# A change to a kernel

A Trainium2 kernel in raw Bass. Each change is traced through the code before it is run; then its result is given, and at the end why.

## The inputs

The reference program's inputs, by name, type and shape:

~~~text
L0_attn_x: float32 [2, 1024, 256]
L0_attn_Wq: float32 [256, 256]
L0_attn_Wk: float32 [256, 256]
L0_attn_Wv: float32 [256, 256]
L0_attn_Wo: float32 [256, 256]
L0_ffn_w_gate_up: float32 [2048, 256]
L0_ffn_w_down: float32 [256, 1024]
L1_attn_Wq: float32 [2048, 256]
L1_attn_Wk: float32 [512, 256]
L1_attn_Wv: float32 [512, 256]
L1_attn_Wo: float32 [256, 2048]
L1_attn_Wkc: float32 [32, 128]
L1_attn_Wgslc: float32 [16, 256]
L1_attn_Wgswa: float32 [16, 256]
L1_ffn_w_gate: float32 [1024, 256]
L1_ffn_w_up: float32 [1024, 256]
L1_ffn_w_down: float32 [256, 1024]
L2_attn_W_in: float32 [256, 4640]
L2_attn_b_in: float32 [4640]
L2_attn_conv_w: float32 [2560, 4]
L2_attn_conv_b: float32 [2560]
L2_attn_A_log: float32 [32]
L2_attn_D_param: float32 [32]
L2_attn_dt_bias: float32 [32]
L2_attn_norm_w: float32 [2048]
L2_attn_W_out: float32 [2048, 256]
L2_attn_b_out: float32 [256]
L2_attn_mup_vector: float32 [4640]
L2_ffn_w1: float32 [704, 256]
L2_ffn_w2: float32 [704, 256]
L2_ffn_w3: float32 [256, 704]
L3_attn_Ws: float32 [256, 32]
L3_attn_Wa: float32 [256, 32]
L3_attn_Wo: float32 [256, 256]
L3_attn_bo: float32 [256]
L3_ffn_router_w: float32 [256, 16]
L3_ffn_W1: float32 [16, 256, 512]
L3_ffn_W2: float32 [16, 512, 256]
~~~

## The kernel

This version passes the check below. Parts that the changes do not touch are left out, as marked.

~~~python
import numpy as np
from contextlib import ExitStack
import concourse.bass as bass
from concourse import mybir
F32 = mybir.dt.float32
U32 = mybir.dt.uint32
I32 = mybir.dt.int32
F32R = mybir.dt.float32r
ALU = mybir.AluOpType
ACT = mybir.ActivationFunctionType
AX = mybir.AxisListType
T = 2048
NT = 16
D = 256
NEG = -1.0e30
X0, XNT0, CONST0, WA0, WF0, WK0, EX0, END = 0, 4096, 8192, 9216, 22224, 28672, 52000, 53200
EW0 = END - 14 * 2048
R0 = END - 24832
# ... lines 19 to 21 left out
        self.sem, self.base = sem, base
class Waits:
    def __init__(self, engine):
        self.engine, self.had = engine, {}
    def wait_ge(self, signal, n):
        n = n + signal.base if n > 0 else 0
        if n > self.had.get(signal.sem.name, 0):
            self.had[signal.sem.name] = n
            self.engine.wait_ge(signal.sem, n)
class Slots:
    def __init__(self, n):
        self.n, self.at, self.freed = n, -1, [None] * n
    def take(self, name, count):
        self.at = (self.at + 1) % self.n
        before, self.freed[self.at] = self.freed[self.at], (name, count)
# ... lines 37 to 47 left out
        self.n, self.at = 0, {}
    def add(self, *key):
        self.n += 1
        self.at[key] = self.n
class Net:
    def __init__(self, nc, ctx, ins, outs):
        self.nc, self.ctx, self.ins, self.outs = nc, ctx, ins, outs
        with nc.sbuf_tensor("whole", [128, END], F32) as self.whole:
            pass
        self.front = ctx.enter_context(nc.sbuf_tensor("front", [128, R0], F32))
        with nc.sbuf_tensor("back", [128, END - R0], F32) as self.back:
            pass
        self.rounded = ctx.enter_context(nc.sbuf_tensor("rounded", [128, END - R0], F32R))
        self.PS = ctx.enter_context(nc.psum_tensor("ps", [128, 8, 512], F32))
# ... lines 62 to 64 left out
        self.xg = nc.dram_tensor("xg", (SLOTS * 128, 258), F32, kind="Internal").ap()
# ... lines 66 to 68 left out
        self.ident = self.sb(CONST0, 128)
        self.mask = self.sb(CONST0 + 128, 128)
        self.ones = self.sb(CONST0 + 256, 128)
# ... lines 72 to 90 left out
    def sbr(self, at, *shape):
        return self.view(self.rounded, at - R0, shape)
    def sbw(self, at, *shape):
        return self.view(self.whole, at, shape)
    def sb(self, at, *shape):
        if at >= R0:
            return self.view(self.back, at - R0, shape)
        return self.view(self.front, at, shape)
# ... lines 99 to 128 left out
        self.net = net
# ... lines 130 to 150 left out
        self.net, self.arrived, self.groups = net, arrived, groups
# ... lines 152 to 156 left out
    def __init__(self, net, name, pairs, more=0):
        self.net, self.pairs, self.after = net, pairs, []
# ... lines 159 to 165 left out
class Norm(Stage):
    def __init__(self, net, XN=None, work=WK0, x=None, inside=False, last=6):
        self.net, self.XN, self.x, self.inside, self.last = net, XN, x, inside, last
        self.st = net.sb(work, 16, 6)
# ... lines 170 to 174 left out
        self.add = net.flag("n_eps", 4 if inside else 0)
# ... lines 176 to 183 left out
        at = (self.last if g == 3 else 6) if self.inside else 2 * (g % 2)
# ... lines 185 to 203 left out
    def dve_stats(self, e, w, g):
        X, four = self.net.X, slice(4 * g, 4 * g + 4)
# ... lines 206 to 231 left out
class Ffn(Stage):
    def __init__(self, net, Wgu, Wd, load, norm, work=WK0, side=None, leave=True):
        self.net, self.Wgu, self.Wd, self.load, self.norm, self.side = net, Wgu, Wd, load, norm, side
        self.tmp = [net.sb(work + 512 * i, 512) for i in range(3)]
        self.H = [net.sb(work + 1536 + 4096 * i, 8, 512) for i in range(2)]
# ... lines 237 to 254 left out
    def pe(self, e, w):
        PS, XNT = self.net.PS, self.net.XNT
        w.wait_ge(self.load.arrived, self.load.total)
        for step in self.order.steps:
            n = self.order.no[step]
            if step[0] == "up":
                _, tt, f = step
                tok = slice(tt * 512, tt * 512 + 512)
# ... lines 263 to 287 left out
        for step in self.order.steps:
# ... lines 289 to 295 left out
    def dve(self, e, w):
        X, PS = self.net.X, self.net.PS
        for step in self.order.steps:
# ... lines 299 to 324 left out
        self.net, self.h = net, heads
# ... lines 326 to 335 left out
        net, h = self.net, self.h
# ... lines 337 to 346 left out
class Heads0(Stage):
    def __init__(self, net):
        self.net = net
        sb, sbr = net.sb, net.sbr
# ... lines 351 to 362 left out
        self.low = [sb(WF0 + 4096 + 1024 * i, 1024) for i in range(2)]
        self.nm = [sb(net.misc + 32 * i, 2, 4, 4) for i in range(2)]
        at = WK0
        self.QS = net.view(net.rounded, at - R0, (8, 1024)).rearrange("p (s h) t -> p s h t", s=2)
        self.KS = net.view(net.rounded, at + 8192 - R0, (8, 1024)).rearrange("p (s h) t -> p s h t", s=2)
        self.high = [sbr(at + 16384 + 1024 * i, 1024) for i in range(2)]
# ... lines 369 to 386 left out
        self.pn, self.an, self.dn, self.gn = [{s: i + 1 for i, s in enumerate(s for s in o if s[0] not in self.OWN)}
                                              for o in self.orders]
        ring = Slots(3)
        self.slot = {}
        for step in p:
# ... lines 392 to 397 left out
        self.products = net.flag("a_products", len(self.pn))
        self.activations = net.flag("a_activations", len(self.an))
        self.results = net.flag("a_dve_results", len(self.dn))
        self.pooled = net.flag("a_pool_results", len(self.gn))
# ... lines 402 to 490 left out
        i, before = self.slot[key]
# ... lines 492 to 497 left out
    def bank(self, key):
        return self.net.PS[:, 5 + self.slot[key][0], :]
# ... lines 500 to 511 left out
    def pe(self, e, w):
        net, PS, XNT, P = self.net, self.net.PS, self.net.XNT, self.products
        for step in self.orders[0]:
# ... lines 515 to 517 left out
            elif kind == "proj":
# ... lines 519 to 523 left out
                tok = slice(k // 2 * 1024 + tt * 512, k // 2 * 1024 + tt * 512 + 512)
# ... lines 525 to 529 left out
            elif kind == "v":
# ... lines 531 to 534 left out
                tok = slice(b * 1024 + i * 128, b * 1024 + i * 128 + 128)
# ... lines 536 to 615 left out
    def act(self, e, w):
        PS, A = self.net.PS, self.activations
        for step in self.orders[1]:
# ... lines 619 to 672 left out
    def dve(self, e, w):
        D, X = self.results, self.net.X
        for step in self.orders[2]:
# ... lines 676 to 758 left out
        G = self.pooled
        for step in self.orders[3]:
# ... lines 761 to 788 left out
    def rows(self, z, h, x, o):
# ... lines 790 to 834 left out
class Heads1(Stage):
    def __init__(self, net):
        self.net = net
        sb = net.sb
# ... lines 839 to 848 left out
        self.G = sb(WK0 + 13312, 16, 16)
        self.sg = sb(WK0 + 13568, 512)
        work = WK0 + 13568
        self.P = [sb(work + 4096 * i, 4, 1024) for i in range(2)]
        self.PT = [sb(work + 8192 + 512 * i, 512) for i in range(3)]
        self.st = [sb(net.misc + 32 * i, 4, 8) for i in range(2)]
# ... lines 855 to 865 left out
        self.ffn, self.Wd, self.before = ffn, Wd, before
        self.units = [(G, qt) for G in range(8) for qt in range(8)]
        p, a, d, g = self.orders = [self.order(k) for k in ("pe", "act", "dve", "pool")]
        self.pn, self.an, self.dn, self.gn = [{s: i + 1 for i, s in enumerate(s for s in o if s[0] not in self.OWN)}
                                              for o in self.orders]
        ring = Slots(3)
        self.slot = {}
        for step in p:
# ... lines 874 to 885 left out
        self.products = net.flag("b_products", len(self.pn))
        self.activations = net.flag("b_activations", len(self.an))
        self.results = net.flag("b_dve_results", len(self.dn))
        self.pooled = net.flag("b_pool_results", len(self.gn))
# ... lines 890 to 925 left out
        for n, (G, qt) in enumerate(self.units):
# ... lines 927 to 947 left out
        for G in range(8):
# ... lines 949 to 969 left out
    def bank(self, key):
        return self.net.PS[:, 4 + self.slot[key][0], :]
    def take(self, w, key):
        before = self.slot[key][1]
# ... lines 974 to 989 left out
    def pe(self, e, w):
        net, PS, XNT, P = self.net, self.net.PS, self.net.XNT, self.products
# ... lines 992 to 995 left out
        for step in self.orders[0]:
# ... lines 997 to 1013 left out
            elif kind == "v":
# ... lines 1015 to 1018 left out
                tok = slice(b * 1024 + i * 128, b * 1024 + i * 128 + 128)
# ... lines 1020 to 1022 left out
            elif kind == "proj":
                _, G, tt, h = step
                b, g = G // 4, G % 4
                tok = slice(b * 1024 + tt * 512, b * 1024 + tt * 512 + 512)
                c = (g * 4 + h) * 128
                o = self.take(w, step)
                for k in range(2):
                    W = self.Wk[:, k, g * 128:g * 128 + 128] if h < 0 else self.Wq[:, k, c:c + 128]
# ... lines 1031 to 1070 left out
    def act(self, e, w):
        PS, A = self.net.PS, self.activations
        for step in self.orders[1]:
# ... lines 1074 to 1109 left out
    def dve(self, e, w):
        X, D = self.net.X, self.results
        for step in self.orders[2]:
# ... lines 1113 to 1177 left out
    def pool(self, e, w):
        S = self.pooled
        for step in self.orders[3]:
# ... lines 1181 to 1188 left out
            elif kind == "rope":
# ... lines 1190 to 1192 left out
                e.tensor_scalar(dst, dst, self.scale, 1.0, ALU.mult, ALU.mult).then_inc(S.sem, 1)
            elif kind == "end":
# ... lines 1195 to 1197 left out
                e.tensor_scalar(self.P[n % 2][:, h, :nk], self.P[n % 2][:, h, :nk], self.st[n % 2][:, 3, h:h + 1], 1.0,
                                ALU.mult, ALU.mult).then_inc(S.sem, 1)
# ... lines 1200 to 1202 left out
class Clear(Stage):
    def __init__(self, net):
        self.net = net
# ... lines 1206 to 1214 left out
    def sp(self, e, w):
        xg = self.net.xg
        w.wait_ge(self.blank, 3)
        for c in range(2):
            e.dma_start(xg[:, 128 * c:128 * c + 128].rearrange("(a p) c -> p a c", p=128),
                        self.zero.unsqueeze(1).broadcast_to([128, SLOTS, 128])).then_inc(self.done.sem, 16)
        e.dma_start(xg[:, 256:258].rearrange("(a p) c -> p a c", p=128), self.spare).then_inc(self.done.sem, 16)
class Mamba(Stage):
    def __init__(self, net):
        self.net = net
        sb, m = net.sb, net.misc
# ... lines 1226 to 1233 stand in the diff
        self.mup, self.bin, self.cw, self.cb, self.Dv, self.nw = (v[:, 0:36], v[:, 36:72], v[:, 72:152], v[:, 152:172],
                                                                  v[:, 172:188], v[:, 188:204])
        self.bm = sb(m + 204, 36)
        self.dv = sb(m + 240, 4, 32)
        self.bout = sb(WK0 + 21520, 256)
        self.BC = sb(WK0, 4, 1024)
        self.BT = sb(WK0 + 4096, 8, 256)
        self.RAW = sb(WK0 + 6144, 2, 1032)
        self.XC = [sb(WA0 + 13376, 2, 1024), sb(WK0 + 8208, 2, 1024)]
        self.sq = [sb(WA0 + 16960 + 512 * i, 512) for i in range(2)]
        self.rs = [sb(EX0 + 1024 + 8 * i, 8) for i in range(2)]
# ... lines 1245 to 1259 stand in the diff
        self.late = Load(net, "w_attn_out", [(self.Wout, "l2_wout")])
class MambaSteps:
    def __init__(self, net, mem):
        self.net, self.m = net, mem
# ... lines 1264 to 1267 left out
        self.lin = s("d_lin", 4)
        self.exp = s("d_exp", 2)
        self.chain = s("d_chain", 15)
# ... lines 1271 to 1282 stand in the diff
        w.wait_ge(m.load.arrived, m.load.total)
        for k in range(2):
            for j in range(4):
# ... lines 1286 to 1289 left out
        for i in range(4):
            t = e.transpose(net.PS[:, 7, i * 128:i * 128 + 128], self.wide[:, i * 128:i * 128 + 128], net.ident)
        t.then_inc(self.back.sem, 1)
    def pe_piece(self, e, w, n):
        net, j = self.net, n - 14
# ... lines 1295 to 1301 stand in the diff
    def act_begin(self, e, w):
        w.wait_ge(self.mm, 1)
        e.activation(self.wide, self.net.PS[:, 6, :], ACT.Copy).then_inc(self.held.sem, 1)
    def act_piece(self, e, w, n):
# ... lines 1306 to 1309 left out
            e.activation(m.dv[:, 3, :], m.dv[:, 3, :], ACT.Exp).then_inc(self.exp.sem, 1)
        elif n == 13:
            w.wait_ge(self.a_in, 1)
# ... lines 1313 to 1321 stand in the diff
                e.activation(m.Wout[:, k, :], m.Wout[:, k, :], ACT.Copy, scale=m.nw[:, k:k + 1])
    def dve_begin(self, e, w):
        net, m, W, c = self.net, self.m, self.W, self.lin
        wide = lambda r: m.dv[:, r:r + 1, :].broadcast_to([128, 16, 32])
# ... lines 1326 to 1338 left out
    def dve_piece(self, e, w, n):
        net, m, W, R, c = self.net, self.m, self.W, self.rows, self.chain
# ... lines 1341 to 1366 left out
            w.wait_ge(self.exp, 2)
            e.tensor_tensor(W[1], m.dt, wide(3), ALU.mult).then_inc(self.a_in.sem, 1)
# ... lines 1369 to 1407 stand in the diff
            "dve": {"stats": (17.0, 18.0, 32.6, 33.6), "rows": (32.0, 32.1, 33.2, 34.0)},
            "pool": {"root": (17.5, 18.5, 32.7, 33.7)}}
    def __init__(self, net, mem, norm, clear):
        self.net, self.m, self.norm, self.clear = net, mem, norm, clear
# ... lines 1412 to 1418 left out
        self.orders = {"pe": p, "act": a, "dve": d, "pool": g}
        self.raws = [s[1:3] for s in p if s[0] == "raw" and s[3] == 0]
        self.raw = {r: i for i, r in enumerate(self.raws)}
        beside = [k for kinds in self.NORM.values() for k in kinds]
        self.pn, self.an, self.dn, self.gn = [{s: i + 1 for i, s in enumerate(s for s in o if s[0] not in beside)}
                                              for o in (p, a, d, g)]
        ring_a, ring_b = Slots(2), Slots(3)
        self.slot = {}
        for step in p:
# ... lines 1428 to 1433 left out
        self.products = net.flag("m_products", len(self.pn))
        self.activations = net.flag("m_activations", len(self.an))
        self.results = net.flag("m_dve_results", len(self.dn))
        self.pooled = net.flag("m_pool_results", len(self.gn))
        self.crep = [net.flag("m_crep%d" % i, 64 * 16) for i in range(2)]
        self.blank = net.flag("m_blank", 1)
    A, B, S, Y = (0, 1), (2, 3, 4), 7, (5, 6)
    def order(self, engine):
        at, steps = self.AT[engine], []
# ... lines 1443 to 1468 left out
    @staticmethod
    def where(n):
# ... lines 1471 to 1484 stand in the diff
    def taps(self, b, i):
        m = self.m
        return m.BC[:, i - 16, :] if i > 15 else m.XC[(i // 2) % 2][:, i % 2, :]
    def take(self, w, key, banks):
        i, before = self.slot[key]
# ... lines 1490 to 1496 left out
    def bank(self, key, banks):
        return self.net.PS[:, banks[self.slot[key][0]], :]
# ... lines 1499 to 1509 stand in the diff
                p = self.take(w, step, self.A)
                tok = slice(b * 1024 + tt * 512, b * 1024 + tt * 512 + 512)
                for k in range(2):
                    t = e.matmul(p, m.Win[:, k, col:col + 128], XNT[:, k, tok], start=(k == 0), stop=(k == 1))
                t.then_inc(P.sem, 1)
            elif kind == "bt":
                _, q, r = step
                p = self.take(w, step, self.B)
                w.wait_ge(self.activations, self.an["silu", q // 2, 16 + q % 2])
                for c in range(4):
                    t = e.transpose(p[:, c * 128:c * 128 + 128],
# ... lines 1521 to 1530 stand in the diff
                w.wait_ge(self.activations, self.an["silu", b, 2 * g + 1])
                for i in range(4):
                    c = c4 * 512 + (2 * step[2] + i // 2) * 128
                    t = e.transpose(p[:, i * 128:i * 128 + 128], m.XC[g % 2][:, i % 2, c:c + 128], ident)
# ... lines 1535 to 1551 stand in the diff
                p = self.take(w, step, self.A)
                for k in range(2):
                    t = e.matmul(p, m.Win[:, k, col:col + 128], XNT[:, k, tok], start=(k == 0), stop=(k == 1))
                t.then_inc(P.sem, 1)
            elif kind == "st":
                w.wait_ge(self.results, self.dn["bd", n])
# ... lines 1558 to 1570 stand in the diff
                w.wait_ge(self.pooled, self.gn["cb", n])
                w.wait_ge(self.results, self.dn["xd", n, 0])
                w.wait_ge(self.results, self.dn["xd", n, 1])
                if n > 0:
                    w.wait_ge(self.results, self.dn["end", n - 1, 0])
# ... lines 1576 to 1598 stand in the diff
                        t = e.matmul(net.PS[r, self.Y[h // 2], v], H[q, :], m.CP[q, o], start=False, stop=True,
                                     skip_group_check=True)
                t.then_inc(P.sem, 1)
            elif kind == "var":
                p = self.take(w, step, self.A)
                w.wait_ge(self.pooled, self.gn["square", n])
# ... lines 1605 to 1608 left out
            elif kind == "out":
                p = self.take(w, step, self.A)
                w.wait_ge(self.pooled, self.gn["gate", n, 0])
                w.wait_ge(self.pooled, self.gn["gate", n, 1])
                for j in range(2):
                    c = c4 * 512 + (2 * step[2] + j) * 128
                    for k in range(2):
                        t = e.matmul(p[:, j * 256:j * 256 + 256], m.Y[:, k, c:c + 128], m.Wout[:, 2 * g + k, :],
                                     start=(k == 0), stop=(k == 1))
# ... lines 1618 to 1624 stand in the diff
        for step in self.orders["act"]:
            kind, n = step[:2]
            if kind == "raw":
# ... lines 1628 to 1633 left out
                e.activation(m.RAW[:, r % 2, 3 + tt * 512:3 + tt * 512 + 512], self.bank(step, self.A),
                             ACT.Identity, scale=m.mup[:, tile:tile + 1],
                             bias=m.bm[:, tile:tile + 1]).then_inc(A.sem, 1)
            elif kind == "silu":
# ... lines 1638 to 1640 left out
                e.activation(dst, dst, ACT.Silu, bias=m.cb[:, i:i + 1]).then_inc(A.sem, 1)
            elif kind == "bt":
                _, q, r = step
                w.wait_ge(self.products, self.pn[step])
                if q > 1:
                    w.wait_ge(self.results, self.dn["bd", 8 * q - 9])
                e.activation(m.BT[:, 4 * r:4 * r + 4, q % 2 * 128:q % 2 * 128 + 128],
                             self.bank(step, self.B).rearrange("p (a b) -> p a b", a=4), ACT.Copy).then_inc(A.sem, 1)
            elif kind == "cb":
                w.wait_ge(self.products, self.pn[step])
# ... lines 1651 to 1657 stand in the diff
                w.wait_ge(self.products, self.pn[step])
                if n > 0:
                    w.wait_ge(self.pooled, self.gn["gate", n - 1, s])
                e.activation(m.Z[s], self.bank(step, self.A), ACT.Silu, scale=m.mup[:, tile:tile + 1],
                             bias=m.bm[:, tile:tile + 1]).then_inc(A.sem, 1)
            elif kind == "square":
                s = step[2]
                c4 = n % 2
                w.wait_ge(self.pooled, self.gn["gate", n, s])
                if n > 0:
                    w.wait_ge(self.products, self.pn["var", n - 1])
                    w.wait_ge(self.pooled, self.gn["square", n - 1])
                e.activation(m.sq[s], m.Y[:, s, c4 * 512:c4 * 512 + 512], ACT.Square).then_inc(A.sem, 1)
            elif kind == "mean":
                w.wait_ge(self.products, self.pn["var", n])
                if n > 1:
                    w.wait_ge(A, self.an["out", n - 2, 0])
                    w.wait_ge(A, self.an["out", n - 2, 1])
                e.activation(m.rs[n % 2], self.bank(("var", n), self.A)[:, 0:8], ACT.Identity, scale=1.0 / 256.0,
                             bias=net.eps).then_inc(A.sem, 1)
            elif kind == "out":
# ... lines 1679 to 1681 left out
                w.wait_ge(self.pooled, self.gn["mean", n])
                if n > 0:
                    w.wait_ge(self.pooled, self.gn["out", n - 1, r])
# ... lines 1685 to 1687 left out
                t.then_inc(A.sem, 1)
            elif kind == "xnt":
                self.wait_read(w)
# ... lines 1691 to 1697 stand in the diff
            half = slice(c4 * 512, c4 * 512 + 512)
            four = slice(c4 * 4, c4 * 4 + 4)
            if kind == "tap":
                _, b, i, k = step
                dst = self.taps(b, i)
                if k == 1:
                    w.wait_ge(self.pooled, self.gn["raw", b, i])
                else:
                    w.wait_ge(D, self.dn["tap", b, i, k - 1])
                e.scalar_tensor_tensor(dst, m.RAW[:, self.raw[b, i] % 2, k:k + 1024], m.cw[:, i * 4 + k:i * 4 + k + 1],
                                       dst, ALU.mult, ALU.add).then_inc(D.sem, 1)
            elif kind == "scan":
# ... lines 1710 to 1723 stand in the diff
                                    [128, 2, 4, 64]), ALU.mult).then_inc(D.sem, 1)
            elif kind == "cp":
                p = self.bank(step, self.B)
# ... lines 1727 to 1765 stand in the diff
                tile = 2 * g + s
                w.wait_ge(self.products, self.pn["across", n])
# ... lines 1768 to 1770 left out
                e.scalar_tensor_tensor(m.Y[:, s, half], m.XC[g % 2][:, s, half], m.Dv[:, tile:tile + 1],
                                       net.PS[:, self.Y[s], :], ALU.mult, ALU.add).then_inc(D.sem, 1)
            elif kind == "stats":
                half = (14, 15, 30, 31)[n]
                w.wait_ge(self.clear.done, 48)
                w.wait_ge(self.pooled, self.gn["out", half, 0])
                w.wait_ge(self.pooled, self.gn["out", half, 1])
# ... lines 1778 to 1781 left out
    def pool(self, e, w):
        net, m, G = self.net, self.m, self.pooled
        e.memset(m.RAW[:, :, 0:3], 0.0).then_inc(self.blank.sem, 1)
        for step in self.orders["pool"]:
            kind, n = step[:2]
            if kind == "raw":
                _, b, i = step
                w.wait_ge(self.blank, 1)
                w.wait_ge(self.activations, self.an["raw", b, i, 0])
                w.wait_ge(self.activations, self.an["raw", b, i, 1])
                if i > 15:
                    q = 2 * b + i % 2
                    if q > 1:
                        w.wait_ge(self.products, self.pn["cb", 8 * q - 9])
                        w.wait_ge(self.results, self.dn["cp", 8 * q - 9])
                else:
                    before = b * 8 + i // 2 - 2
                    if before >= 0:
                        w.wait_ge(self.results, self.dn["end", 2 * before + 1, i % 2])
                e.tensor_scalar(self.taps(b, i), m.RAW[:, self.raw[b, i] % 2, 0:1024], m.cw[:, i * 4:i * 4 + 1], 1.0,
                                ALU.mult, ALU.mult).then_inc(G.sem, 1)
            elif kind == "sel":
                u = n // 2
# ... lines 1805 to 1817 stand in the diff
                y = m.Y[:, s, n % 2 * 512:n % 2 * 512 + 512]
                w.wait_ge(self.results, self.dn["end", n, s])
                w.wait_ge(self.activations, self.an["gate", n, s])
                e.tensor_tensor(y, y, m.Z[s], ALU.mult).then_inc(G.sem, 1)
            elif kind == "square":
                w.wait_ge(self.activations, self.an["square", n, 0])
                w.wait_ge(self.activations, self.an["square", n, 1])
# ... lines 1825 to 1829 left out
            elif kind == "out":
                b, g, c4 = self.where(n)
                i = b * 8 + c4 * 4 + 2 * step[2]
                w.wait_ge(self.activations, self.an[step])
                if n > 1:
                    w.wait_ge(G, self.gn["out", n - 2, step[2]])
# ... lines 1836 to 1839 left out
    def sp(self, e, w):
        m = self.m
        for n in range(self.N):
            b, g, c4 = self.where(n)
# ... lines 1844 to 1846 left out
            if n > 1:
                w.wait_ge(self.results, self.dn["cp", n - 2])
# ... lines 1849 to 1851 left out
class Quantize:
    def __init__(self, net):
        self.net = net
# ... lines 1855 to 1861 left out
        self.st = net.sb(WA0 + 10816, 12)
# ... lines 1863 to 1867 left out
        self.low = net.flag("q_low", 3)
        self.high = net.flag("q_high", 3)
# ... lines 1870 to 1873 left out
    def dve_piece(self, e, w, n):
        st = self.st
# ... lines 1876 to 1886 left out
        elif n in (8, 16, 24):
            k = n // 8 - 1
            W, Q = self.all3[k]
# ... lines 1890 to 1895 left out
class Ternary(Stage):
    def __init__(self, net, mem, q, steps, before):
        self.net, self.m, self.q, self.steps, self.before = net, mem, q, steps, before
        at = R0 + 256
        self.XP = [net.sbr(at + 2048 * i, 2, 2, 512) for i in range(2)]
        self.H = [net.sbr(at + 4096 + 1024 * i, 2, 512) for i in range(9)]
        self.tmp = [net.sb(at + 13312 + 512 * i, 512) for i in range(3)]
        self.prod = [net.sb(at + 14848 + 512 * i, 512) for i in range(3)]
# ... lines 1904 to 1926 left out
    def rows(f):
        return 64 if f == 5 else 128
    def pe(self, e, w):
        PS, q, norm = self.net.PS, self.q, self.before.norm
        for step in self.order.steps:
# ... lines 1932 to 1967 left out
    def high(self, e, w, n):
# ... lines 1969 to 1974 left out
        for step in self.order.steps:
# ... lines 1976 to 1997 left out
    def dve(self, e, w):
        X, PS = self.net.X, self.net.PS
        for step in self.order.steps:
# ... lines 2001 to 2022 left out
        net = self.net
        for step in self.order.steps:
# ... lines 2025 to 2045 left out
        sb = net.sb
# ... lines 2047 to 2059 left out
        self.G = [sb(MW + 258 * i, 258) for i in range(3)] + [sb(P0 + 1024 + 258 * i, 258) for i in range(5)]
# ... lines 2061 to 2066 left out
    def __init__(self, net, first, last, signal=None):
        self.net, self.first, self.last = net, first, last
        self.arrived = signal or net.flag("w_experts", 32 * 16)
        self.after = []
# ... lines 2071 to 2079 left out
        self.net, self.first, self.arrived, self.router, self.attend = net, first, arrived, router, attend
# ... lines 2081 to 2089 left out
class Bias3(Stage):
    def __init__(self, net, mem):
        self.net, self.m = net, mem
        self.added = net.flag("b_added", 16)
    def pool(self, e, w):
        X = self.net.X
# ... lines 2096 to 2098 left out
class Router(Stage):
    def __init__(self, net, mem, clear):
        self.net, self.m, self.clear = net, mem, clear
        MW, sb = mem.MW, net.sb
# ... lines 2103 to 2106 left out
        self.both, self.S, self.before = (sb(MW + 1280 + 256 * i, 16, 16) for i in range(3))
# ... lines 2108 to 2161 left out
    def pe_count(self, e, w):
# ... lines 2163 to 2169 left out
        e.matmul(PS[:, 5, 256:272], net.ones, self.S[:, :, 15], start=True, stop=True,
                 skip_group_check=True).then_inc(self.cum.sem, 1)
# ... lines 2172 to 2295 left out
class Attend3(Stage):
    def __init__(self, net, mem, router, bias, experts, units):
        self.net, self.m, self.router, self.bias, self.units = net, mem, router, bias, units
        self.experts = experts
        N = len(units)
# ... lines 2301 to 2372 left out
    def end(self, i):
# ... lines 2374 to 2437 left out
    def act(self, e, w):
        PS, A = self.net.PS, self.activations
# ... lines 2440 to 2511 left out
class Experts(Stage):
    def __init__(self, net, mem, router, weights):
# ... lines 2514 to 2521 left out
        N = len(self.G)
# ... lines 2523 to 2529 left out
    def pe_turn(self, e, w, s):
        N = len(self.G)
# ... lines 2532 to 2610 left out
    def sp(self, e, w):
        xg, N, att = self.net.xg, len(self.G), self.attend
# ... lines 2613 to 2622 left out
class Combine(Stage):
# ... lines 2624 to 2629 left out
    def dve(self, e, w):
        X, Y = self.net.X, self.m.YT
# ... lines 2632 to 2652 left out
def stages(net):
# ... lines 2654 to 2678 left out
    scan = MambaScan(net, m, Norm(net, last.XN, CONST0 + 784, inside=True), clear)
# ... lines 2680 to 2788 left out
~~~

## The check

Each version is built for the chip and then run in the instruction-level simulator with its race detector on. The run must end, and the outputs must be finite and agree with the reference within bounds. A version can fail by a data race, a semaphore race, a deadlock, NaN or inf, wrong values, a read of memory that it has not written, or a refusal by the build. The simulator fills memory that was never written with NaN and refuses most reads of bytes that still belong to an earlier tile. The race detector takes semaphore waits and drains, with what follows from them, as order. Queue order serves between TensorE's matmuls and transposes, except in the row-tile case below; on another engine it does not order a compute instruction's write after an earlier compute instruction's read, whatever the distance. It also counts as data races, when nothing orders them, two engines on one PSUM bank and 32-partition quadrant, reads included; two matmuls from different row tiles of one tiling mode into one bank and quadrant; and two Pool instructions in which different Q7 cores both read or both write the same 16 partitions, the cores being counted from each operand's start partition. A wait on an engine's compute instruction covers its earlier compute instructions. Most reads of SBUF or PSUM bytes last written under another tensor's name are refused, padding included.

## Change 1, to the kernel above

~~~diff
--- before.py
+++ after.py
@@ -1226,8 +1226,7 @@
         self.Win = sb(WA0, 2, 4640)
         self.Wout = sb(WA0 + 9280, 16, 256)
         self.Crep = sb(WA0 + 15936, 1024)
-        self.sel = [net.sbr(R0 + 128 * i, 128) for i in range(2)]
-        self.ident4 = sb(EX0, 512)
+        self.ident8 = sb(EX0, 512)
         self.dt = sb(EX0 + 512, 16, 32)
         self.vec = sb(m, 204)
         v = self.vec
@@ -1245,15 +1244,18 @@
         self.mhalf = sb(EX0 + 1048, 8)
         self.pair = net.sbr(EX0 + 1056, 64)
         self.XD = sb(WK0 + 10256, 8, 256)
-        self.LT = sb(WK0 + 12304, 4, 8, 128)
+        self.LT = sb(WK0 + 12304, 2, 4, 256).rearrange("p c h (i t) -> p c h i t", i=4)
+        self.H = [sb(WK0 + 14352 + 64 * i, 64) for i in range(8)]
+        self.selA = [net.sbr(WK0 + 14864 + 512 * i, 4, 128) for i in range(2)]
+        self.selP = [net.sbr(WK0 + 15888 + 256 * i, 2, 128) for i in range(2)]
         self.Y = sb(WK0 + 16400, 2, 1024)
         self.CP = sb(WK0 + 18448, 1024)
-        self.R = net.sbr(WK0 + 19472, 2048)
+        self.Ra = net.sbr(WK0 + 19472, 1024)
+        self.Rp = net.sbr(WK0 + 20496, 1024)
         self.Z = [sb(WK0 + 21520 + 512 * i, 512) for i in range(2)]
         self.Bd = sb(WK0 + 22544, 4, 4, 32)
-        self.H = [sb(WK0 + 23056 + 64 * i, 64) for i in range(4)]
-        self.ach = sb(m + 368, 8)
-        self.CB = sb(WA0 + 15424, 512)
+        self.ach = sb(WK0 + 23056, 16)
+        self.CB = sb(WA0 + 15424, 256)
         self.O = [sb(WA0 + 17984 + 512 * i, 512) for i in range(2)]
         self.load = Load(net, "w_attn", [(self.Win, "l2_win"), (self.vec, "l2_vec"),
                                          (self.dv, "l2_dt"), (self.bout, "l2_bout")])
@@ -1271,12 +1273,12 @@
         self.a_in = s("d_a_in", 1)
         self.a = s("d_a", 1)
         self.turned = s("d_turned", 4)
-        self.r = s("d_rows", 4)
+        self.r = s("d_rows", 8)
         self.prod = s("d_products", 17)
         self.high = s("d_high", 4)
         self.W = [net.sb(WA0 + 13376 + 512 * i, 16, 32) for i in range(6)]
         self.wide = net.sb(WA0 + 13376 + 512 * 5, 512)
-        self.rows = net.sb(WA0 + 16448, 2048)
+        self.rows = net.sb(WA0 + 16448, 1024)
     def pe_begin(self, e, w):
         net, m = self.net, self.m
         p = net.PS[:, 6, :]
@@ -1295,7 +1297,7 @@
         if 0 <= j < 4:
             w.wait_ge(self.a, 1)
             w.wait_ge(self.lin, 1)
-            w.wait_ge(self.r, j - 1)
+            w.wait_ge(self.r, 2 * j - 2)
             for i in range(4):
                 t = e.transpose(net.PS[0:32, 6 + j % 2, i * 128:i * 128 + 128], self.W[1][:, j * 4 + i, :], net.ident)
             t.then_inc(self.turned.sem, 1)
@@ -1313,9 +1315,10 @@
             e.activation(W[1], W[1], ACT.Exp, scale=-1.0).then_inc(self.a.sem, 1)
         elif n in (20, 21):
             w.wait_ge(self.prod, 17)
-            for j in (2 * n - 40, 2 * n - 39):
+            high, q = ((m.Ra, slice(0, 64)), (m.Rp, slice(64, 128)))[n - 20]
+            for j in range(2):
                 o = slice(j * 512, j * 512 + 512)
-                e.activation(m.R[0:64, o], self.rows[0:64, o], ACT.Copy).then_inc(self.high.sem, 1)
+                e.activation(high[q, o], self.rows[q, o], ACT.Copy).then_inc(self.high.sem, 1)
         if 10 <= n < 18:
             w.wait_ge(m.late.arrived, 16)
             for k in (2 * n - 20, 2 * n - 19):
@@ -1369,39 +1372,44 @@
         elif 15 <= n < 19:
             j = n - 15
             w.wait_ge(self.turned, j + 1)
-            e.tensor_copy(R[0:32, j * 512:j * 512 + 512], net.PS[0:32, 6 + j % 2, :]).then_inc(self.r.sem, 1)
-            w.wait_ge(self.r, j + 1)
+            for s in range(2):
+                e.tensor_copy(R[32 * s:32 * s + 32, j * 256:j * 256 + 256].rearrange("p (i t) -> p i t", i=4),
+                              net.PS[0:32, 6 + j % 2, :].rearrange("p (i s t) -> p s i t", i=4, s=2)[:, s]).then_inc(
+                                  self.r.sem, 1)
+            w.wait_ge(self.r, 2 * j + 2)
             for i in range(4 * j, 4 * j + 4):
-                o = slice(i * 128, i * 128 + 128)
-                e.tensor_tensor_scan(R[32:64, o], R[0:32, o], net.ones[0:32, :], 1.0, ALU.mult,
+                o = slice(i * 64, i * 64 + 64)
+                e.tensor_tensor_scan(R[64:128, o], R[0:64, o], net.ones[0:64, 0:64], 1.0, ALU.mult,
                                      ALU.mult).then_inc(self.prod.sem, 1)
         elif n == 19:
             w.wait_ge(self.prod, 16)
-            e.memset(R[0:32, 0:2048:128], 0.0).then_inc(self.prod.sem, 1)
+            e.memset(R[0:64, 0:1024:64], 0.0).then_inc(self.prod.sem, 1)
         elif n in (22, 23):
             w.wait_ge(self.prod, 17)
-            for j in (2 * n - 44, 2 * n - 43):
+            rounded, high, low = ((m.Ra, slice(0, 64), slice(64, 128)), (m.Rp, slice(64, 128), slice(0, 64)))[n - 22]
+            for j in range(2):
                 o = slice(j * 512, j * 512 + 512)
-                w.wait_ge(self.high, j + 1)
-                e.tensor_tensor(m.R[64:128, o], R[0:64, o], m.R[0:64, o], ALU.subtract)
+                w.wait_ge(self.high, 2 * n - 44 + j + 1)
+                e.tensor_tensor(rounded[low, o], R[high, o], rounded[high, o], ALU.subtract)
     def pool_begin(self, e, w):
         m, ident = self.m, self.net.ident
         e.memset(m.mhalf, -0.5)
         e.tensor_tensor(m.pair, ident[:, 0:64], ident[:, 64:128], ALU.add)
-        for i in range(4):
-            e.tensor_copy(m.ident4[:, i * 128:i * 128 + 128], ident)
+        e.tensor_tensor(m.ident8.rearrange("p (a b) -> p a b", a=8),
+                        ident[:, 0:64].unsqueeze(1).broadcast_to([128, 8, 64]),
+                        ident[:, 64:128].unsqueeze(1).broadcast_to([128, 8, 64]), ALU.add)
 class MambaScan(Stage):
     N = 32
     AT = {
-        "pe": {"raw": (-2.5, -2), "scan": (-1.1, -1, -0.8, -0.6), "xd": (-0.75, -0.6), "cp": (-0.2,),
-             "cb": (-0.74,), "st": (0.05,), "within": (0.25,), "across": (0.6,), "gate": (0.15, 0.3), "var": (1.45,),
+        "pe": {"raw": (-2.5, -2), "scan": (-1.1, -0.8), "xd": (-0.75, -0.6), "cp": (-0.2,),
+             "cb": (-0.74,), "st": (0.05, 0.2), "within": (0.25, 0.35), "across": (0.6,), "gate": (0.15, 0.3), "var": (1.45,),
              "out": (1.85, 2.2)},
         "act": {"raw": (-2.45, -2), "silu": (-1.4, -1.2), "cb": (-0.5,), "gate": (0.15, 0.35),
              "square": (1.05, 1.1), "mean": (1.45,), "out": (1.95, 2.2)},
         "dve": {"tap1": (-1.8, -1.7), "tap2": (-1.8, -1.5), "tap3": (-1.8, -1.4),
-             "scan": (-1, -0.8, -0.65, -0.5), "xd": (-0.65, -0.4), "cp": (-0.25,), "bd": (-0.4,), "cb": (-0.4,),
-             "h": (0.2, 0.3, 0.3, 0.5), "end": (0.65, 0.7)},
-        "pool": {"raw": (-2.45, -2.2), "sel": (-1.1,), "cb": (-0.5,), "gate": (0.55, 0.6), "square": (1.15,),
+             "scan": (-1, -0.65), "xd": (-0.65, -0.4), "cp": (-0.25,), "bd": (-0.4,), "cb": (-0.4,),
+             "h": (0.2, 0.2, 0.3, 0.3, 0.3, 0.3, 0.5, 0.5), "end": (0.65, 0.7)},
+        "pool": {"raw": (-2.45, -2.2), "sel": (-2.3,), "cb": (-0.5,), "gate": (0.55, 0.6), "square": (1.15,),
              "mean": (1.42,), "out": (1.85, 2.35)},
     }
     NORM = {"pe": {"turn": (32.5, 32.6, 33.3, 34.2)}, "act": {"xnt": (32.6, 32.7, 33.4, 34.3)},
@@ -1471,14 +1479,14 @@
         return n // 16, n // 2 % 8, n % 2
     @staticmethod
     def last_chunk(n, i):
-        return n % 2 == 1 and i == 3
+        return n % 2 == 1 and i == 7
     @staticmethod
     def state(n, i):
-        return n // 2 * 7 + n % 2 * 4 + i
+        return n // 2 * 15 + n % 2 * 8 + i
     @staticmethod
     def reader(st):
-        c = st % 7 + 1
-        return st // 7 * 2 + c // 4
+        c = st % 15 + 1
+        return st // 15 * 2 + c // 8
     def wait_read(self, w):
         for s in range(2):
             w.wait_ge(self.products, self.pn["gate", self.N - 1, s])
@@ -1499,11 +1507,12 @@
     def pe(self, e, w):
         net, m, P = self.net, self.m, self.products
         ident, XNT = net.ident, net.XNT
-        S = net.PS[:, self.S, 0:256].rearrange("p (c d) -> p c d", c=4)
+        S = net.PS[:, self.S, :].rearrange("p (c d) -> p c d", c=8)
         for step in self.orders["pe"]:
             kind, n = step[:2]
             b, g, c4 = self.where(n)
             tok = slice(b * 1024 + c4 * 512, b * 1024 + c4 * 512 + 512)
+            cols = slice(b * 512 + c4 * 256, b * 512 + c4 * 256 + 256)
             if kind == "raw":
                 _, b, i, tt = step
                 col = 2048 + i * 128
@@ -1521,10 +1530,12 @@
                                     m.BC[:, q % 2, r * 512 + c * 128:r * 512 + c * 128 + 128], ident)
                 t.then_inc(P.sem, 1)
             elif kind == "scan":
-                hh = 4 * g + step[2]
                 p = self.take(w, step, self.B)
-                e.matmul(p, m.pair[:, hh:hh + 1].broadcast_to([128, 128]), m.R[:, tok], start=True,
-                         stop=True).then_inc(P.sem, 1)
+                w.wait_ge(self.pooled, self.gn["sel", n // 2 * 2])
+                for j in range(2):
+                    t = e.matmul(p[:, 256 * j:256 * j + 256], m.selA[g % 2][:, 2 * step[2] + j, :], m.Ra[:, cols],
+                                 start=True, stop=True)
+                t.then_inc(P.sem, 1)
             elif kind == "xd":
                 p = self.take(w, step, self.B)
                 w.wait_ge(self.activations, self.an["silu", b, 2 * g])
@@ -1535,17 +1546,20 @@
                 t.then_inc(P.sem, 1)
             elif kind == "cp":
                 p = self.take(w, step, self.B)
-                w.wait_ge(self.pooled, self.gn["sel", n // 2 * 2])
-                e.matmul(p, m.sel[g % 2], m.R[:, tok], start=True, stop=True).then_inc(P.sem, 1)
+                for s in range(2):
+                    t = e.matmul(p.rearrange("p (i s t) -> p s i t", i=4, s=2)[:, s], m.selP[g % 2][:, s, :],
+                                 m.Rp[:, cols], start=True, stop=True)
+                t.then_inc(P.sem, 1)
             elif kind == "cb":
                 q = slice(32 * (g % 4), 32 * (g % 4) + 32)
                 p = self.take(w, step, self.B)
                 w.wait_ge(self.activations, self.an["silu", b, 16 + g // 4])
                 w.wait_ge(self.activations, self.an["silu", b, 18 + g // 4])
                 for i in range(4):
-                    o = slice(c4 * 512 + i * 128, c4 * 512 + i * 128 + 128)
-                    t = e.matmul(p[:, i * 128:i * 128 + 128], m.BC[q, g // 4, o], m.BC[q, 2 + g // 4, o], start=True,
-                                 stop=True)
+                    for s in range(2):
+                        o = slice(c4 * 512 + i * 128 + s * 64, c4 * 512 + i * 128 + s * 64 + 64)
+                        t = e.matmul(p[64 * s:64 * s + 64, i * 64:i * 64 + 64], m.BC[q, g // 4, o],
+                                     m.BC[q, 2 + g // 4, o], start=True, stop=True)
                 t.then_inc(P.sem, 1)
             elif kind == "gate":
                 col = (2 * g + step[2]) * 128
@@ -1558,13 +1572,15 @@
                 w.wait_ge(self.results, self.dn["xd", n, 0])
                 w.wait_ge(self.results, self.dn["xd", n, 1])
                 if n > 0:
-                    w.wait_ge(self.results, self.dn["h", n - 1, 3 if n % 2 else 2])
+                    w.wait_ge(self.results, self.dn["h", n - 1, 7 if n % 2 else 6])
+                s = step[2]
+                q = slice(64 * s, 64 * s + 64)
                 for i in range(4):
-                    if self.last_chunk(n, i):
+                    if self.last_chunk(n, 2 * i + s):
                         continue
                     for h in range(4):
-                        t = e.matmul(S[32 * h:32 * h + 32, i, :], m.Bd[:, i, h, :],
-                                     m.XD[:, 4 * c4 + i, h * 64:h * 64 + 64], start=True, stop=True)
+                        t = e.matmul(S[32 * h:32 * h + 32, 2 * i + s, :], m.Bd[q, i, h, :],
+                                     m.XD[q, 4 * c4 + i, h * 64:h * 64 + 64], start=True, stop=True)
                 t.then_inc(P.sem, 1)
             elif kind == "within":
                 w.wait_ge(self.results, self.dn["cb", n])
@@ -1576,23 +1592,26 @@
                     w.wait_ge(self.results, self.dn["end", n - 1, 1])
                 for i in range(4):
                     c = 4 * c4 + i
-                    v = slice(i * 128, i * 128 + 128)
                     for h in range(4):
+                        s = h // 2 if step[2] == 0 else 1 - h // 2
+                        q = slice(64 * s, 64 * s + 64)
                         r = slice(64 * (h % 2), 64 * (h % 2) + 64)
-                        t = e.matmul(net.PS[r, self.Y[h // 2], v], m.XD[:, c, h * 64:h * 64 + 64], m.LT[:, h, c, :],
-                                     start=(i == 0), stop=True, skip_group_check=True)
+                        v = slice(i * 128 + s * 64, i * 128 + s * 64 + 64)
+                        t = e.matmul(net.PS[r, self.Y[h // 2], v], m.XD[q, c, h * 64:h * 64 + 64],
+                                     m.LT[q, c4, h, i, :], start=(i == 0 and step[2] == 0), stop=True,
+                                     skip_group_check=True)
                 t.then_inc(P.sem, 1)
             elif kind == "across":
                 w.wait_ge(self.results, self.dn["cp", n])
-                w.wait_ge(self.results, self.dn["h", n, 2])
-                for i in range(4):
-                    c = 4 * c4 + i
+                w.wait_ge(self.results, self.dn["h", n, 5])
+                for i in range(8):
+                    c = 8 * c4 + i
                     if c == 0:
                         continue
-                    o = slice(c * 128, c * 128 + 128)
-                    v = slice(i * 128, i * 128 + 128)
-                    w.wait_ge(self.results, self.dn[("h", n, i - 1) if i else ("h", n - 1, 3)])
-                    H = m.H[self.state(n, i - 1) % 4]
+                    o = slice(c * 64, c * 64 + 64)
+                    v = slice(i * 64, i * 64 + 64)
+                    w.wait_ge(self.results, self.dn[("h", n, i - 1) if i else ("h", n - 1, 7)])
+                    H = m.H[self.state(n, i - 1) % 8]
                     for h in range(4):
                         q = slice(32 * h, 32 * h + 32)
                         r = slice(64 * (h % 2), 64 * (h % 2) + 64)
@@ -1618,7 +1637,7 @@
                 t.then_inc(P.sem, 1)
             elif kind == "turn":
                 w.wait_ge(self.results, self.dn["end", self.N - 1, 1])
-                w.wait_ge(self.results, self.dn["h", self.N - 1, 2])
+                w.wait_ge(self.results, self.dn["h", self.N - 1, 6])
                 self.norm.pe_turn(e, w, n)
     def act(self, e, w):
         net, m, A = self.net, self.m, self.activations
@@ -1651,7 +1670,7 @@
                 if n > 0:
                     w.wait_ge(self.results, self.dn["cb", n - 1])
                     w.wait_ge(self.pooled, self.gn["cb", n - 1])
-                e.activation(m.CB, self.bank(step, self.B), ACT.Copy).then_inc(A.sem, 1)
+                e.activation(m.CB, self.bank(step, self.B)[:, 0:256], ACT.Copy).then_inc(A.sem, 1)
             elif kind == "gate":
                 s = step[2]
                 tile = 2 * self.where(n)[1] + s
@@ -1691,7 +1710,7 @@
                 self.norm.act_out(e, w, n)
     def dve(self, e, w):
         net, m, D = self.net, self.m, self.results
-        S = net.PS[:, self.S, 0:256].rearrange("p (c d) -> p c d", c=4)
+        S = net.PS[:, self.S, :].rearrange("p (c d) -> p c d", c=8)
         for step in self.orders["dve"]:
             kind, n = step[:2]
             b, g, c4 = self.where(n)
@@ -1710,14 +1729,14 @@
                 h = step[2]
                 w.wait_ge(self.products, self.pn[step])
                 if n > 1:
-                    w.wait_ge(self.products, self.pn["within", n - 2])
-                e.tensor_tensor_scan(m.LT[:, h, four, :].rearrange("p a b -> p (a b)"), self.bank(step, self.B),
-                                     m.ident4, 0.0, ALU.mult, ALU.add).then_inc(D.sem, 1)
+                    w.wait_ge(self.products, self.pn["within", n - 2, 1])
+                e.tensor_tensor_scan(m.LT[:, c4, 2 * h:2 * h + 2].rearrange("p h a b -> p (h a b)"), self.bank(step, self.B),
+                                     m.ident8, 0.0, ALU.mult, ALU.add).then_inc(D.sem, 1)
             elif kind == "xd":
                 c = c4 * 4 + 2 * step[2]
                 w.wait_ge(self.products, self.pn[step])
                 if n > 1:
-                    w.wait_ge(self.products, self.pn["within", n - 2])
+                    w.wait_ge(self.products, self.pn["within", n - 2, 1])
                 e.tensor_tensor(m.XD[:, c:c + 2, :].rearrange("p c (h d) -> p c h d", h=4),
                                 self.bank(step, self.B).rearrange("p (c h d) -> p c h d", c=2, h=4),
                                 m.dt[:, b * 8 + c:b * 8 + c + 2, 4 * g:4 * g + 4].unsqueeze(3).broadcast_to(
@@ -1727,39 +1746,39 @@
                 w.wait_ge(self.products, self.pn[step])
                 if n > 1:
                     w.wait_ge(self.products, self.pn["across", n - 2])
-                    for i in range(4):
+                    for i in range(8):
                         if not self.last_chunk(n - 2, i):
                             w.wait_ge(D, self.dn["h", n - 2, i])
-                e.tensor_copy(m.ach[:, four], p[:, 127:512:128])
+                e.tensor_copy(m.ach[:, 8 * c4:8 * c4 + 8], p[:, 63:512:64])
                 w.wait_ge(self.crep[c4], 64 * (n // 2 + 1))
                 e.tensor_tensor(m.CP[:, half], m.Crep[:, half], p, ALU.mult).then_inc(D.sem, 1)
             elif kind == "bd":
-                for h in range(4):
+                for h in range(2):
                     w.wait_ge(D, self.dn["scan", n, h])
                 w.wait_ge(self.activations, self.an["bt", n // 8, c4])
                 if n > 0:
-                    w.wait_ge(self.products, self.pn["st", n - 1])
+                    w.wait_ge(self.products, self.pn["st", n - 1, 1])
                 e.tensor_tensor(m.Bd, m.BT[:, four, 32 * g:32 * g + 32].unsqueeze(2).broadcast_to([128, 4, 4, 32]),
-                                m.LT[:, :, four, 127:128].rearrange("p h c o -> p c h o").broadcast_to(
+                                m.LT[:, c4, :, :, 63:64].rearrange("p h c o -> p c h o").broadcast_to(
                                     [128, 4, 4, 32]), ALU.mult).then_inc(D.sem, 1)
             elif kind == "cb":
                 w.wait_ge(D, self.dn["bd", n])
                 w.wait_ge(self.activations, self.an[step])
-                t = m.LT[:, 0:3, four, :].rearrange("p h a b -> p h (a b)")
-                e.tensor_tensor(t, t, m.CB.unsqueeze(1).broadcast_to([128, 3, 512]), ALU.mult).then_inc(D.sem, 1)
+                t = m.LT[:, c4, 0:3].rearrange("p h a b -> p h (a b)")
+                e.tensor_tensor(t, t, m.CB.unsqueeze(1).broadcast_to([128, 3, 256]), ALU.mult).then_inc(D.sem, 1)
             elif kind == "h":
                 i = step[2]
                 st = self.state(n, i)
-                w.wait_ge(self.products, self.pn["st", n])
-                if st > 3:
-                    w.wait_ge(self.products, self.pn["across", self.reader(st - 4)])
-                new, old = m.H[st % 4], m.H[(st - 1) % 4]
+                w.wait_ge(self.products, self.pn["st", n, i % 2])
+                if st > 7:
+                    w.wait_ge(self.products, self.pn["across", self.reader(st - 8)])
+                new, old = m.H[st % 8], m.H[(st - 1) % 8]
                 if c4 + i == 0:
                     e.tensor_copy(new, S[:, i, :]).then_inc(D.sem, 1)
                 else:
-                    w.wait_ge(D, self.dn[("h", n, i - 1) if i else ("h", n - 1, 3)])
+                    w.wait_ge(D, self.dn[("h", n, i - 1) if i else ("h", n - 1, 7)])
                     w.wait_ge(D, self.dn["cp", n])
-                    e.scalar_tensor_tensor(new, old, m.ach[:, 4 * c4 + i:4 * c4 + i + 1], S[:, i, :], ALU.mult,
+                    e.scalar_tensor_tensor(new, old, m.ach[:, 8 * c4 + i:8 * c4 + i + 1], S[:, i, :], ALU.mult,
                                            ALU.add).then_inc(D.sem, 1)
             elif kind == "end":
                 s = step[2]
@@ -1805,13 +1824,15 @@
                 g = u % 8
                 if u > 1:
                     w.wait_ge(self.products, self.pn["cp", n - 3])
-                e.tensor_copy(m.sel[g % 2].rearrange("p (a b) -> p a b", a=4),
-                              m.pair[:, 32 + 4 * g:36 + 4 * g].unsqueeze(2).broadcast_to(
-                                  [128, 4, 32])).then_inc(G.sem, 1)
+                both = m.pair.rearrange("p (s h) -> p s h", s=2)[:, :, 4 * g:4 * g + 4]
+                e.tensor_copy(m.selA[g % 2].rearrange("p h (s t) -> p h s t", s=2),
+                              both.rearrange("p s h -> p h s").unsqueeze(3).broadcast_to([128, 4, 2, 64]))
+                e.tensor_copy(m.selP[g % 2].rearrange("p s (h d) -> p s h d", h=4),
+                              both.unsqueeze(3).broadcast_to([128, 2, 4, 32])).then_inc(G.sem, 1)
             elif kind == "cb":
                 w.wait_ge(self.activations, self.an[step])
                 w.wait_ge(self.results, self.dn["bd", n])
-                t = m.LT[:, 3, n % 2 * 4:n % 2 * 4 + 4, :].rearrange("p a b -> p (a b)")
+                t = m.LT[:, n % 2, 3].rearrange("p a b -> p (a b)")
                 e.tensor_tensor(t, t, m.CB, ALU.mult).then_inc(G.sem, 1)
             elif kind == "gate":
                 s = step[2]
~~~

### Trace

1. Hunks, in order.
- Memory: `sel` goes, `ident4` becomes `ident8`; `LT` shrinks to 2×4×256; `H` grows to 8; `selA`, `selP`, `Ra`, `Rp` are new under `rounded`; `ach` moves; `CB` is 256 wide.
- Steps: `d_rows` 4 to 8, `rows` 1024 wide; PE waits `r` at `2 * j - 2`; ACT fills `Ra[0:64]`, `Rp[64:128]`.
- DVE piece: two copies per `j`, 64-column scans, new memset stride, new subtracts. Pool builds `ident8`.
- `AT`: `scan` has 2 times, `st` and `within` 2, `h` 8, `sel` earlier. `last_chunk`, `state`, `reader` count 64-token chunks.
- PE: `S` spans bank 7; `scan` and `cp` use selectors; `cb` writes 64×64 blocks; `st` and `within` use rows `q` of 64; `across` has 8 trips; `turn` waits `h` 6.
- ACT `cb` reads columns 0:256. DVE `scan`, `xd`, `cp`, `bd`, `cb`, `h` and Pool `sel`, `cb` follow the new shapes and keys.

2. Layout, offsets from `WK0`. `LT` 12304 to 14352, `H` to 14864, `selA` to 15888, `selP` to 16400, where `Y` starts. `Ra` 19472 to 20496 and `Rp` to 21520 fill the old `R`. `ach` sits at 51728 to 51744 absolute, below `EX0` = 52000. `R0` = 28368, so `selA` at 43536 lies inside `rounded`. Pool writes `selA` and `selP` under `rounded` before PE reads them under that name. None of these ranges overlap.

3. Semaphore `r`. Each `j` adds 2, total 8. PE at `j` = 2 rewrites bank 6 and waits for 2, both copies of `j` = 0; `j` = 3 waits for 4; `j` = 0 and 1 give no wait. DVE waits `2 * j + 2` before scanning columns `256 * j` to `256 * j + 256`, which the two copies wrote on partitions 0:32 and 32:64. The counts meet.

4. `prod` and `high`. Sixteen scans plus the memset give 17. ACT adds `high` 1, 2 for `Ra` and 3, 4 for `Rp`; DVE waits `2 * n - 44 + j + 1`: 1, 2 at `n` = 22 and 3, 4 at `n` = 23. Do the subtracts break the equal-start rule for two SBUF inputs? `R[high, o]` and `rounded[high, o]` share `high`, and the scan reads `R[0:64]` with `ones[0:64]`. Both halves of `Ra` and `Rp` end up written.

5. Selectors. PE `scan` waits `gn["sel", n // 2 * 2]`, raised by the second Pool copy, which covers the first. `cp` lost this wait, but `scan` of the same `n` (time -1.1) precedes it (-0.2) on PE. Pool rewrites `selA[g % 2]` after `pn["cp", n - 3]`, which follows the scans of unit `u - 2`. Closed on both sides. The body of `order` is left out; the keys `("st", n, s)` are taken from the use of `step[2]`.

6. `H` ring. `n` = 1, `i` = 0: `st` = 8, `reader(0)` = 0. `n` = 1, `i` = 6: `st` = 14, `reader(6)` = 0. `n` = 2, `i` = 0: `st` = 15, `reader(7)` = 1, and `across` 1 does read `H[7]`. `n` = 31, `i` = 6: `st` = 239, `reader(231)` = 30. The reader is always an earlier `n`, so no cycle forms. `("h", n, 7)` is named only for even `n`.

7. Bank 7, DVE against PE. The new line is `w.wait_ge(self.products, self.pn["st", n, i % 2])`. At `n` = 0, `i` = 0, DVE waits for `("st", 0, 0)` only and runs `e.tensor_copy(new, S[:, 0, :])`, a read of bank 7 on all four quadrants. `("st", 0, 1)` writes `S[32 * h:32 * h + 32, 2 * i + 1, :]`, chunks 1, 3, 5, 7 of the same bank, quadrants 0 to 3. Does either wait for the other?
- PE side: `st` waits `bd` of `n`, `xd` of `n`, and `h` of `n - 1`. By `AT` these DVE steps stand at -0.65 and -0.4, ahead of `h` 0 at 0.2. `take` of ring `B` hands over banks 2 to 4, and the DVE steps that it waits for before `("st", n, 1)` stand ahead of `h` 0 too.
- DVE side: `("st", 0, 1)` stands at 0.2 on PE. The last printed DVE wait on `products` ahead of `h` 0 is `scan` of `n` = 1 at 0.0, on a PE step at -0.1. `scan` 1 and `xd` 0 of `n` = 1, at 0.35, come after. The taps reach PE through `raw` steps, at offsets -2.5 and -2 against -1.8 for the first tap.
The Trainium skill, PSUM — Partial Sum Buffer, states that two engines on one bank and quadrant collide even at disjoint columns. The old code had one `st` step, and every `h` waited for all of it. This pair is unordered, for every `n`: a bank conflict. `h` with `i` = 1 waits for `("st", n, 1)`, so only `i` = 0 is exposed.

8. Bank 7, PE against PE. `("st", n, 0)` takes `m.Bd[0:64]`, `("st", n, 1)` takes `m.Bd[64:128]`: both 64×32 tiles, different row tiles, same bank and quadrants. The same page says software must synchronise different row tiles on one bank, and the check withholds queue order there. The waits of the second step repeat those of the first, and none follows from `("st", n, 0)`. A full-array `gate` matmul lies between them at 0.15; whether a change of tiling mode orders them, the Trainium skill does not say. A possible second race.

9. `within`. Step 0: `h` = 0, 1 use rows 0:64 into bank 5; `h` = 2, 3 use rows 64:128 into bank 6, so each bank sees one row tile. Step 1 swaps them: rows 64:128 into bank 5, with the same waits as step 0 and `cb` and `gate` matmuls between. This is the exposure of step 8 again, later in the order. The flags hold: `start` at `i` = 0 of step 0 clears bank 5 quadrants 0–1 (`h` = 0) and 2–3 (`h` = 1), the other columns overwrite on clear bits, and `across` then adds.

10. Remaining places. `cb` writes partitions 0:64 and 64:128, columns 0:256, from one row tile `q`; ACT reads exactly 0:256. PE `scan` and `cp` write all 512 columns with `start=True` and no accumulation; `p[:, 63:512:64]` gives 8 values for `ach`. `across` puts `h` = 0, 1 in different quadrants of bank 5 and `h` = 2, 3 in bank 6. DVE `scan` and `xd` wait `("within", n - 2, 1)`, the last reader of that half of `LT` and `XD`. `bd` waits `("st", n - 1, 1)` before rewriting `Bd`. These close.

11. Weighing. Steps 2 to 6 and 10 show no refusal, deadlock or unwritten read in the printed lines. Step 7 gives an unordered DVE read and PE write of bank 7 from `n` = 0 on, on any schedule, and ranks first. The row-tile pairs of steps 8 and 9 are possible and of the same kind. The forecast is a data race on PSUM bank 7 at the first unit of `MambaScan`.

Verdict before the run: it fails with a data race (chance of passing: 7 in 100).

### Result

The version failed with a data race.

~~~text
PsumBankConflict: PSUM bank conflict (core 0): PE WRITE(ps) and the earlier PE WRITE(ps) both use PSUM bank 7, partitions 0-31, and nothing orders them: the earlier instruction is PE instruction #4814 and engine PE is only synchronized with PE instructions through #4799. PSUM collision: two Tensor Engine matmuls from different row tiles (stationary operands at SBUF partitions 0 and 64, tiling mode 64x32) write the same PSUM bank quadrant (partitions 0-31 and 0-31) without ordering. The PE array runs different row tiles of one tiling mode concurrently; on trn2 this is NRT error 1004 (PSUM_COLLISION) at 4 or more fp32 columns per matmul and silently wrong sums at 1-2 columns.
Prior Instruction I-7227 :  PE Matmult out=[dt.float32@ps_set+3968:[[4096, 32], [1, 64]]] in=[dt.float32@back_set+11328:[[24832, 64], [1, 64]], dt.float32@back_set+23232:[[24832, 64], [1, 32]]] start_tensor_calc=True stop_tensor_calc=True tile_size=(64, 32) tile_position=(0, 0) 
Current Instruction I-7236 :  PE Matmult out=[dt.float32@ps_set+3648:[[4096, 32], [1, 64]]] in=[dt.float32@back_set+1599808:[[24832, 64], [1, 64]], dt.float32@back_set+1612096:[[24832, 64], [1, 32]]] start_tensor_calc=True stop_tensor_calc=True tile_size=(64, 32) tile_position=(64, 0) 
~~~

## Trying a fix

Step 8 found this: I-7227 (rows 0, chunk 6) and I-7236 (rows 64, chunk 1) are `st` steps 0 and 1 in bank 7. Step 1 must wait for step 0; so must `within` (step 9), and `h` must wait for both `st` steps (step 7).

~~~diff
--- before.py
+++ after.py
@@ -1574,4 +1574,6 @@
                 if n > 0:
                     w.wait_ge(self.results, self.dn["h", n - 1, 7 if n % 2 else 6])
+                if step[2]:
+                    w.wait_ge(P, self.pn["st", n, 0])
                 s = step[2]
                 q = slice(64 * s, 64 * s + 64)
@@ -1591,4 +1593,6 @@
                     w.wait_ge(self.results, self.dn["end", n - 1, 0])
                     w.wait_ge(self.results, self.dn["end", n - 1, 1])
+                if step[2]:
+                    w.wait_ge(P, self.pn["within", n, 0])
                 for i in range(4):
                     c = 4 * c4 + i
@@ -1770,5 +1774,5 @@
                 i = step[2]
                 st = self.state(n, i)
-                w.wait_ge(self.products, self.pn["st", n, i % 2])
+                w.wait_ge(self.products, self.pn["st", n, 1])
                 if st > 7:
                     w.wait_ge(self.products, self.pn["across", self.reader(st - 8)])
~~~

The waits on `products` order each second row tile after the first, in bank 7 and in banks 5 and 6. Every `h` now reads bank 7 only after both `st` steps. No count changes. A cycle is unlikely: `h` 1, also at 0.2 on DVE, already waited for `("st", n, 1)`, whose own waits name earlier DVE steps. The remaining risk is a fault in the later units that the stopped run never reached. Chance of passing: 83 in 100.

The patched version passed the check.

The run confirms that the three waits together satisfy the check; the patched version was not run on a chip. The patch cures the reported fault: `st` step 1 starts only when step 0 is complete. It gives up the overlap of `h` 0 with `("st", n, 1)`. The waits in `within` and `h` were not tested alone. That the waits of `st` name earlier DVE steps rests on the left-out `order`.

## Why change 1 failed

The deciding rule stands in the Trainium skill, PSUM — Partial Sum Buffer: software must order matmuls from different row tiles of one tiling mode that write one bank and quadrant. The kernel before the change took all 128 rows of `m.Bd[:, i, h, :]`, so no two `st` matmuls came from different row tiles and queue order served.

A run on a chip could end with error 1004, which the skill gives at four or more fp32 columns; these matmuls write 64. No chip run shows whether the matmuls between the pair would keep the two apart.

The trace in hindsight. The reported pair is that of step 8, which the trace called "A possible second race"; the outcome was ranked on step 7's DVE read instead. Step 11 is false in "ranks first": the simulator stopped on two PE matmuls. Step 8's doubt is settled for the check: the matmuls between them, where `AT` places `gate` at 0.15, gave no order that the race detector counts. The faults of steps 7 and 9 were not reported; the patched version orders both, by a changed wait in `h` and a new one in `within`, but that does not prove them, and no run showed either alone. Step 5's keys, the ordering by `AT` in steps 7 to 9, and step 7's remark on `take` rested on left-out lines.

To carry over. When two matmuls from different row tiles of one tiling mode write the same PSUM bank and quadrant, check that a semaphore wait, direct or through another engine, or an explicit drain orders the second after the first; a matmul of another tiling mode in between did not count as order here. Check too that waits order another engine's read of that bank and quadrant against every matmul that writes there, before it or after it.
